# A change to a kernel

A Trainium2 kernel in raw Bass. Each change is traced through the code before it is run; then its result is given, and at the end why.

## The inputs

From the reference program:

~~~python
kernel_name = 'mk_decoder_preln_d1_seqx_r8_d22f24'
~~~

The reference program's inputs, by name, type and shape:

~~~text
x: float32 [16, 128, 256]
ctx_1024: float32 [16, 128, 128]
fside_BxSx2_0: float32 [16, 128, 2]
L0_attn_q_w: float32 [256, 256]
L0_attn_q_b: float32 [256]
L0_attn_k_w: float32 [16, 256]
L0_attn_k_b: float32 [16]
L0_attn_v_w: float32 [16, 256]
L0_attn_v_b: float32 [16]
L0_attn_o_w: float32 [256, 256]
L0_attn_o_b: float32 [256]
L0_xattn_Wq: float32 [256, 256]
L0_xattn_Wkv: float32 [128, 512]
L0_xattn_Wout: float32 [256, 256]
L0_xattn_bout: float32 [256]
L0_ffn_router_w: float32 [16, 256]
L0_ffn_w_gate: float32 [16, 256, 176]
L0_ffn_w_up: float32 [16, 256, 176]
L0_ffn_w_down: float32 [16, 176, 256]
L0_ffn_sh_gate: float32 [256, 704]
L0_ffn_sh_up: float32 [256, 704]
L0_ffn_sh_down: float32 [704, 256]
L0_ffn_sh_gate_w: float32 [256, 1]
~~~

## The kernel

This version passes the check below. Parts that the changes do not touch are left out, as marked.

~~~python
from contextlib import ExitStack
import concourse.bass as bass
from concourse import mybir
F32 = mybir.dt.float32
F32R = mybir.dt.float32r
BF16 = mybir.dt.bfloat16
ALU = mybir.AluOpType
ACT = mybir.ActivationFunctionType
AX = mybir.AxisListType
P = 128
NB = 16
D = 256
# ... lines 13 to 22 left out
VW = 32
STACK_DMAS = 6
NE, TOPK, FE = 16, 4, 176
NSH = 4
FH = (NE + NSH) * FE
TOK = NB * P
TT = 512
NT = TOK // TT
CA, CB = 5, 6
CG = CA + CB
UG = CG * NT
# ... lines 34 to 36 left out
LASTC = FH - (FH // P) * P
# ... lines 38 to 42 left out
def need(eng, sem, value):
    if isinstance(value, int) and value <= 0:
        return
    eng.wait_ge(sem, value)
# ... lines 47 to 58 left out
def prepare(nc, io, g, tmp):
    def sb(name, shape, dt=F32):
        return tmp.enter_context(nc.sbuf_tensor(name, shape, dt))
    def sem(name):
        return tmp.enter_context(nc.semaphore(name))
# ... lines 64 to 73 left out
    x, s1, mid, acc = g["x"], g["s1"], g["mid"], g["acc"]
    ident, nident, identb = g["ident"], g["nident"], g["identb"]
    w_in, row_in, pos_in, ob_in, wb_in = (sem(n) for n in ("w_in", "row_in", "pos_in", "ob_in", "wb_in"))
    cleared, built, consts = sem("cleared"), sem("built"), sem("consts")
    wT_done, wT_out, turned, trig_done = (sem(n) for n in ("wT_done", "wT_out", "turned", "trig_done"))
    rows_zero, permuted = sem("rows_zero"), sem("permuted")
    turned_row = sem("turned_row")
    with nc.Block() as block:
        @block.sync
        def _(sp):
            for i, name in enumerate(("q_w", "o_w")):
                sp.dma_start(qo_nat[:, i], io[name].rearrange("(r p) n -> p r n", p=P)).then_inc(w_in, 16)
            for i, name in enumerate(("k_w", "v_w", "router_w")):
                sp.dma_start(kvr_nat[0:UH, i], io[name]).then_inc(w_in, 16)
            sp.dma_start(kvr_nat[NE:NE + 1, 2], io["sh_gate_w"].rearrange("k n -> n k")).then_inc(w_in, 16)
            sp.dma_start(pos[:], io["pos"].rearrange("b p c -> p b c")).then_inc(pos_in, 16)
            for n in range(4):
                sp.dma_start(x[:, 4 * n:4 * n + 4, :], io["x"][4 * n:4 * n + 4].rearrange("b p d -> p b d")).then_inc(g["x_in"][min(n, 1)], 16)
            sp.dma_start(g["ob"][:, 0, :], io["o_b"].rearrange("(a n) -> a n", a=1).partition_broadcast(P)).then_inc(ob_in, 16)
            sp.dma_start(g["ob"][:, 1, :], io["bout"].rearrange("(a n) -> a n", a=1).partition_broadcast(P)).then_inc(ob_in, 16)
            sp.wait_ge(ob_in, 32)
# ... lines 95 to 110 left out
        def _(pool):
            nc.gpsimd.memset(bias_row[:], 0.0).then_inc(rows_zero, 1)
            nc.gpsimd.memset(ident[:], 0.0).then_inc(cleared, 1)
# ... lines 114 to 117 left out
            for t, v in ((ident, 1.0), (nident, -1.0)):
                nc.gpsimd.affine_select(out=t[:], in_=t[:], compare_op=ALU.not_equal, fill=v, base=0,
                                        pattern=[[-1, P]], channel_multiplier=1).then_inc(built, 1)
            nc.gpsimd.affine_select(out=g["mask_q"][:], in_=g["mask_q"][:], compare_op=ALU.is_ge, fill=MASKED, base=0,
                                    pattern=[[0, 4], [-1, P]], channel_multiplier=1).then_inc(built, 1)
            nc.gpsimd.affine_select(out=g["mask_k"][:], in_=g["mask_k"][:], compare_op=ALU.is_ge, fill=MASKED, base=0,
                                    pattern=[[0, 4], [1, P]], channel_multiplier=-1).then_inc(built, 1)
            pool.wait_ge(built, 1)
            nc.gpsimd.tensor_copy(identb[:], ident[:]).then_inc(built, 1)
# ... lines 127 to 132 left out
        def _(dve):
# ... lines 134 to 146 left out
            nc.vector.tensor_scalar(av[:, 0, :, :, 1], pos[:], FREQ1, None, ALU.mult).then_inc(turned, 1)
# ... lines 148 to 151 left out
            nc.vector.tensor_scalar(turns[:], af, 1 / (2 * 3.141592653589793), ROUND, ALU.mult, ALU.add).then_inc(turned, 1)
            dve.wait_ge(turned, 4)
            nc.vector.tensor_scalar(turns[:], turns[:], ROUND, None, ALU.subtract).then_inc(turned, 1)
# ... lines 155 to 157 left out
            nc.vector.scalar_tensor_tensor(a1, tf, -TWO_PI_HI, a1, ALU.mult, ALU.add).then_inc(turned, 1)
            dve.wait_ge(turned, 6)
            nc.vector.scalar_tensor_tensor(a1, tf, -TWO_PI_LO, a1, ALU.mult, ALU.add).then_inc(consts, 1)
# ... lines 161 to 170 left out
            for k in range(KC):
                for r in range(2):
                    nc.vector.tensor_copy(g["wqT"][:, k, :].rearrange("p (d h) -> p h d", h=UH)[:, 8 * r:8 * r + 8, :],
                                          s1[:, 0, P * (2 * k + r):P * (2 * k + r) + P].rearrange("p (h d) -> p h d", d=HD_A)).then_inc(wT_out, 1)
            dve.wait_ge(wT_done, 2)
            nc.vector.tensor_copy(g["woT"][:].rearrange("p k n -> p (k n)"), s1[:, 1, :]).then_inc(wT_out, 1)
# ... lines 177 to 181 left out
            nc.vector.tensor_copy(g["wr"][:], small[:, 2, :, 0:NE + 1]).then_inc(wT_out, 1)
# ... lines 183 to 205 left out
def self_attention(nc, g, tmp):
    def sb(name, shape, dt=F32):
        return tmp.enter_context(nc.sbuf_tensor(name, shape, dt))
    def sem(name):
        return tmp.enter_context(nc.semaphore(name))
    x, s1, s2, mid, acc = g["x"], g["s1"], g["s2"], g["mid"], g["acc"]
# ... lines 212 to 231 left out
    stack_in = [sem(f"stack_in{i}") for i in range(SLOTS)]
    mrow_in = [sem(f"mrow_in{i}") for i in range(SLOTS)]
    (init, ln_stats, ln_aggr, eps_done, rstd_done, xn_done, trx_done, xnT_done, proj_done, qkv_out, q_hi, q_split,
     k_hi, ks_done, ob_added, s1_done, max_done, mx_hi, mx_split, mT_done, mT_out, s2_done, exp_done, pv_done, sums_out, tb_done, rc_done,
     o_normed, trO_done, oT_done, out_done, x_added) = (sem("a_" + n) for n in (
# ... lines 237 to 239 left out
    AHEAD = 4
    LN_AHEAD = 5
    widened, tab_done, tab_out = sem("widened"), sem("tab_done"), sem("tab_out")
# ... lines 243 to 247 left out
    with nc.Block() as block:
        @block.sync
        def _(sp):
            def step(j, c):
                if valid(j, c + 3, NB):
                    b, s, r = at(j, c + 3)
                    sp.wait_ge(q_split, b + 1)
                    need(sp, s2_done, 2 * b - 6)
                    for row, part in ((0, qhi), (32, qhi), (64, qlo)):
                        for k in range(KC):
                            sp.dma_start(qs[row + 8 * k:row + 8 * k + 8, s].bitcast(F32),
                                         part[:, s % 2, k, :].bitcast(F32)).then_inc(stack_in[s], 16)
                if valid(j, c + 1, NB):
                    b, s, r = at(j, c + 1)
                    sp.wait_ge(mT_out, b + 1)
                    sp.dma_start(qs[MROW:MROW + 2, s].bitcast(F32), mT[:, s % 2, :].bitcast(F32)).then_inc(mrow_in[s], 16)
            steps(sp, step, -LN_AHEAD, 1, 2, NB)
        @block.gpsimd
        def _(pool):
            nc.gpsimd.memset(v[:], 1.0).then_inc(init, 1)
            def step(j, c):
                if valid(j, c + 3, NB):
# ... lines 270 to 275 left out
                    nc.gpsimd.tensor_tensor(qhi[:, p].rearrange("p k t -> p (k t)"), qf[:, p].rearrange("p k t -> p (k t)"), g["zero"][:, 0:1].broadcast_to([P, D]), ALU.add).then_inc(q_hi, 1)
                    pool.wait_ge(q_hi, b + 1)
                    nc.gpsimd.tensor_tensor(qlo[:, p], qf[:, p], qhi[:, p].bitcast(F32), ALU.subtract).then_inc(q_split, 1)
# ... lines 279 to 281 left out
                    nc.gpsimd.tensor_tensor(ks[0:96, s], kf[:, p], g["zero"][0:96, 0:1].broadcast_to([96, P]), ALU.add).then_inc(k_hi, 1)
# ... lines 283 to 294 left out
        def _(dve):
            nc.vector.memset(ks[:].bitcast(F32), 1.0).then_inc(init, 1)
            def step(j, c):
                moments, ahead, split, p1, done = (valid(j, c + d, NB) for d in (LN_AHEAD, AHEAD, 3, 2, -1))
# ... lines 299 to 302 left out
                done = done and not (isinstance(b0, int) and b0 < 0)
# ... lines 304 to 310 left out
                if ahead:
                    dve.wait_ge(rstd_done, b + 1)
                    need(dve, trx_done, b - 1)
                    nc.vector.tensor_scalar(xn[:, s % 2, :], x[:, b, :], mv[:, s, 0:1], rstd[:, s, 1:2],
                                            ALU.subtract, ALU.mult).then_inc(xn_done, 1)
                for n in tables(c):
                    need(dve, tab_done, n - 1)
                    for pair in range(2):
                        src = trig[:, n // 4, 4 * (n % 4):4 * (n % 4) + 4, :].unsqueeze(3).broadcast_to([P, 4, 4, UH])
                        nc.vector.tensor_scalar(wide[:, n % 2, :, 64 * pair:64 * pair + 64].rearrange("p b (f h) -> p b f h", h=UH), src,
                                                -1.0 if (n // 4, pair) == (0, 0) else 1.0, None, ALU.mult).then_inc(widened, 1)
# ... lines 322 to 326 left out
                if done:
# ... lines 328 to 332 left out
                    nc.vector.tensor_tensor(o[:, sl0 % 2, :].rearrange("p (g i d) -> p i g d", i=4, g=4), pv[:, :, :, 0:HD_A],
                                            rcv.unsqueeze(3).broadcast_to([P, 4, 4, HD_A]), ALU.mult).then_inc(o_normed, 1)
                row_max(1)
                if split:
                    b3, s3, _ = at(j, c + 3)
                    dve.wait_ge(k_hi, b3 + 1)
                    nc.vector.tensor_tensor(ks[32:64, s3], kf[32:64, s3 % 2], ks[32:64, s3].bitcast(F32), ALU.subtract).then_inc(ks_done, 1)
# ... lines 340 to 349 left out
                if p1:
# ... lines 351 to 354 left out
                    nc.vector.tensor_tensor(mxs[:, sl1 % 2, 1, :], mx[:], mxs[:, sl1 % 2, 0, :], ALU.subtract).then_inc(mx_split, 1)
            steps(dve, step, -LN_AHEAD, 1, 2, NB)
        @block.scalar
        def _(act):
            def step(j, c):
# ... lines 360 to 366 left out
                if valid(j, c - 1, NB):
# ... lines 368 to 370 left out
                    nc.scalar.copy(sums[:], acc[:]).then_inc(sums_out, 1)
                exps(0)
                if valid(j, c - 1, NB):
                    b, s, _ = at(j, c - 1)
                    act.wait_ge(trO_done, b + 1)
                    nc.scalar.copy(oT[:, s % 2].rearrange("p k t -> p (k t)"), mid[:, 0:D]).then_inc(oT_done, 1)
                if valid(j, c + 1, NB):
# ... lines 378 to 382 left out
                    nc.scalar.copy(mT[:, s % 2, :], acc[0:32, 384:512]).then_inc(mT_out, 1)
                exps(1)
                if valid(j, c + AHEAD, NB):
# ... lines 386 to 388 left out
                    nc.scalar.copy(xnT[:, p].rearrange("p k t -> p (k t)"), mid[:, 0:D]).then_inc(xnT_done, 1)
# ... lines 390 to 397 left out
                    nc.scalar.copy(v[:, s, 0:HD_A], mid[:, 384:400]).then_inc(qkv_out, 1)
                for n in tables(c):
                    act.wait_ge(tab_done, n + 1)
                    nc.scalar.copy(rope[:, n // 4, 4 * (n % 4):4 * (n % 4) + 4, :].rearrange("p b t -> p (b t)"),
                                   s2[:, n % 2, 0, :]).then_inc(tab_out, 1)
            steps(act, step, -LN_AHEAD, 1, 2, NB)
        @block.tensor
        def _(pe):
            def step(j, c):
# ... lines 407 to 410 left out
                ahead, p1, pm, p2, done = (valid(j, c + d, NB) for d in (AHEAD, 2, 1, 0, -1))
# ... lines 412 to 418 left out
                    nc.tensor.matmul(s1[:, n % 2, :], g["identb"][:], g["mask_q"][:], start=True, stop=False)
# ... lines 420 to 432 left out
                        nc.tensor.matmul(s2[:, u, q, :], g["identb"][:], g["mask_k"][:], start=True, stop=False)
# ... lines 434 to 436 left out
                def values(u):
# ... lines 438 to 443 left out
                    for q in range(2):
                        row = VW * (2 * u + q)
# ... lines 446 to 453 left out
                            last = nc.tensor.transpose(mid[:, P * k:P * k + P], xn[:, sl3 % 2, P * k:P * k + P], g["ident"][:])
# ... lines 455 to 459 left out
                            last = nc.tensor.transpose(s2[:, n % 2, 0, P * q:P * q + P], wide[:, n % 2, q, :], g["ident"][:])
# ... lines 461 to 481 left out
                        last = nc.tensor.transpose(acc[:, P * i:P * i + P], sums[:, P * i:P * i + P], g["ident"][:])
# ... lines 483 to 489 left out
                        last = nc.tensor.transpose(mid[:, P * k:P * k + P], o[:, sl0 % 2, P * k:P * k + P], g["ident"][:])
# ... lines 491 to 512 left out
def cross_attention(nc, io, g, tmp):
    def sb(name, shape, dt=F32):
        return tmp.enter_context(nc.sbuf_tensor(name, shape, dt))
    def sem(name):
        return tmp.enter_context(nc.semaphore(name))
    x, s1, s2, mid, acc = g["x"], g["s1"], g["s2"], g["mid"], g["acc"]
# ... lines 519 to 544 left out
    q_in = [sem(f"q_in{i}") for i in range(SLOTS)]
    k_in = [sem(f"k_in{i}") for i in range(SLOTS)]
    mrow_in = [sem(f"b_mrow_in{i}") for i in range(SLOTS)]
    ctx_in = [sem(f"ctx_in{i}") for i in range(2)]
    (init, ln_stats, ln_aggr, eps_done, rstd_done, xn_done, trx_done, xcT_done, qk_done, qk_swapped, qk_out, sin_done,
     turned, qk_hi, qk_lo, ob_added, v_done, v_out, s1_done, max_done, mx_hi, mx_split, mT_done, mT_out, s2_done, exp_done,
     q_spread_a, q_spread_p, k_spread_p, k_spread_v, sums_out, tb_done, pv_done, rc_done, o_normed, trO_done, oT_done, out_done, x_added) = (sem("b_s_" + n) for n in (
# ... lines 552 to 555 left out
    LN_AHEAD, PROJ_AHEAD, TURN_AHEAD, V_AHEAD = 7, 6, 5, 2
# ... lines 557 to 564 left out
    def k_spread_half(eng, ops, j, c, u, done):
# ... lines 566 to 570 left out
        ops.tensor_tensor(k_spread[:, s % 2, 8 * u:8 * u + 8, :].rearrange("p (n i) t -> p n i t", n=2),
                          kst[0:MROW, s, 2 * u:2 * u + 2, :].unsqueeze(2).broadcast_to([MROW, 2, 4, P]),
                          of_head[0:MROW].unsqueeze(1).unsqueeze(3).broadcast_to([MROW, 2, 4, P]), ALU.mult).then_inc(done, 1)
    with nc.Block() as block:
        @block.sync
        def _(sp):
            def stack(j, c, dst, w, parts, done):
# ... lines 578 to 580 left out
                sp.wait_ge(qk_lo, bt + 1)
                for n in range(TERMS):
                    sp.dma_start(dst[32 * n:32 * n + 32, s].bitcast(F32),
                                 parts[n][:, par, w, half, :].bitcast(F32)).then_inc(done[s], 16)
            def step(j, c):
# ... lines 586 to 590 left out
                if has(j, c + 1):
                    b, s, r = at(j, c + 1)
                    sp.wait_ge(mT_out, b + 1)
                    sp.dma_start(q_spread[MROW:MROW + 2, s % 2].bitcast(F32), mT[:, s % 2, :].bitcast(F32)).then_inc(mrow_in[s], 16)
                if c % 2 and has(j, c + LN_AHEAD):
                    b, p = batch(j, c + LN_AHEAD)
                    need(sp, trx_done, b - 1)
                    sp.dma_start(ctx[:, p, :], io["ctx"][b]).then_inc(ctx_in[p], 16)
# ... lines 599 to 604 left out
        def _(pool):
            nc.gpsimd.memset(v[:], 1.0).then_inc(init, 1)
            def step(j, c):
                if has(j, c + 1):
# ... lines 609 to 611 left out
                    nc.gpsimd.tensor_tensor(q_spread[0:MROW, s % 2, 8:16, :].rearrange("p (n i) t -> p n i t", n=2),
                                            qst[:, s, 2:4, :].unsqueeze(2).broadcast_to([MROW, 2, 4, P]),
                                            of_head[0:MROW].unsqueeze(1).unsqueeze(3).broadcast_to([MROW, 2, 4, P]), ALU.mult).then_inc(q_spread_p, 1)
                k_spread_half(pool, nc.gpsimd, j, c, 0, k_spread_p)
                if c % 2 == 0 and has(j, c + PROJ_AHEAD):
# ... lines 617 to 619 left out
                    nc.gpsimd.tensor_tensor(by_sin[:].rearrange("p (a t) -> p a t", a=4), swapped[:].rearrange("p (a t) -> p a t", a=4),
                                            g["rope"][:, 0, b, :].unsqueeze(1).broadcast_to([P, 4, P]), ALU.mult).then_inc(sin_done, 1)
                if c % 2 and has(j, c + TURN_AHEAD):
                    b, p = batch(j, c + TURN_AHEAD)
                    pool.wait_ge(qk_hi, b + 1)
                    nc.gpsimd.tensor_tensor(qklo[:, p].rearrange("p a b t -> p (a b t)"), by_cos[:],
                                            qkhi[:, p].rearrange("p a b t -> p (a b t)").bitcast(F32), ALU.subtract).then_inc(qk_lo, 1)
# ... lines 627 to 636 left out
        def _(dve):
            def step(j, c):
                even = c % 2 == 0
                b1, sl1, _ = at(j, c + 2)
                p1, done = has(j, c + 2), has(j, c - 1)
# ... lines 642 to 650 left out
                if done:
# ... lines 652 to 659 left out
                    nc.vector.tensor_tensor(o[:, par, P * half:P * half + P].rearrange("p (i g d) -> p i g d", i=4, g=4), pv[:, :, :, 0:HD_B],
                                            rcv.unsqueeze(3).broadcast_to([P, 4, 4, HD_B]), ALU.mult).then_inc(o_normed, 1)
# ... lines 662 to 681 left out
                if p1:
# ... lines 683 to 686 left out
                    nc.vector.tensor_tensor(mxs[:, sl1 % 2, 1, :], mx[:], mxs[:, sl1 % 2, 0, :], ALU.subtract).then_inc(mx_split, 1)
                k_spread_half(dve, nc.vector, j, c, 1, k_spread_v)
                if ln:
                    dve.wait_ge(rstd_done, b + 1)
                    need(dve, trx_done, b - 1)
                    nc.vector.tensor_scalar(xn[:, p, :], x[:, b, :], mv[:, p, 0:1], rstd[:, p, 1:2],
                                            ALU.subtract, ALU.mult).then_inc(xn_done, 1)
                if even and has(j, c + PROJ_AHEAD):
# ... lines 695 to 697 left out
                    nc.vector.tensor_tensor(by_cos[:].rearrange("p (a t) -> p a t", a=4), mid[:].rearrange("p (a t) -> p a t", a=4),
                                            g["rope"][:, 1, b, :].unsqueeze(1).broadcast_to([P, 4, P]), ALU.mult).then_inc(qk_out, 1)
            steps(dve, step, FIRST, ENTER, LOOPED, LAST)
        @block.scalar
        def _(act):
            def step(j, c):
                even = c % 2 == 0
                def exps(u):
                    if has(j, c):
# ... lines 707 to 709 left out
                        nc.scalar.activation(pt[:, u].rearrange("p h q -> p (h q)"), s2[:, u].rearrange("p a n -> p (a n)"),
# ... lines 711 to 722 left out
                if has(j, c - 1):
# ... lines 724 to 726 left out
                    nc.scalar.copy(sums[:], acc[:]).then_inc(sums_out, 1)
                if even and has(j, c + V_AHEAD):
                    b, p = batch(j, c + V_AHEAD)
                    act.wait_ge(v_done, b + 1)
                    if isinstance(b, int) and b == 0:
                        act.wait_ge(init, 1)
                    nc.scalar.copy(v[:, p, :, 0:HD_B], mid[:, 0:D].rearrange("p (h d) -> p h d", h=NH_B)).then_inc(v_out, 1)
# ... lines 734 to 736 left out
                if not even and has(j, c - 3) and has(j, c - 2):
                    b, p = batch(j, c - 3)
                    act.wait_ge(trO_done, b + 1)
                    nc.scalar.copy(oT[:, p].rearrange("p k t -> p (k t)"), mid[:, 0:D]).then_inc(oT_done, 1)
                if not even and has(j, c + TURN_AHEAD):
                    b, p = batch(j, c + TURN_AHEAD)
                    act.wait_ge(turned, b + 1)
                    if not (isinstance(b, int) and b < 2):
# ... lines 745 to 747 left out
                    nc.scalar.copy(qkhi[:, p].rearrange("p a b t -> p (a b t)"), by_cos[:]).then_inc(qk_hi, 1)
                if even and has(j, c + PROJ_AHEAD):
                    b, p = batch(j, c + PROJ_AHEAD)
                    act.wait_ge(trx_done, b + 1)
                    nc.scalar.copy(xcT[:, p].rearrange("p k t -> p (k t)"), mid[:, 0:3 * P]).then_inc(xcT_done, 1)
                spread_queries((0, 1) if even else (1,))
                if has(j, c + 1):
                    b, s, _ = at(j, c + 1)
                    act.wait_ge(mT_done, b + 1)
                    if not (isinstance(b, int) and b < 2):
                        _, s_2, r_2 = at(j, c - 1)
                        act.wait_ge(mrow_in[s_2], 16 * (r_2 + 1))
                    nc.scalar.copy(mT[:, s % 2, :], acc[0:32, 384:512]).then_inc(mT_out, 1)
                exps(1)
                spread_queries((2, 3))
                if even and has(j, c + PROJ_AHEAD):
# ... lines 764 to 766 left out
                    nc.scalar.copy(swapped[0:64, :], mid[64:P, :])
                    nc.scalar.copy(swapped[64:P, :], mid[0:64, :]).then_inc(qk_swapped, 1)
            steps(act, step, FIRST, ENTER, LOOPED, LAST)
        @block.tensor
        def _(pe):
            def step(j, c):
# ... lines 773 to 778 left out
                def scores(n):
# ... lines 780 to 787 left out
                    nc.tensor.matmul(s1[:, n % 2, :], qst[:, sl1, n, :], k_spread[:, sl1 % 2, 4 * n:4 * n + 4, :],
                                     start=True, stop=True).then_inc(s1_done, 1)
                def shifted(u):
# ... lines 791 to 798 left out
                    for q in range(2):
                        last = nc.tensor.matmul(s2[:, u, q, :], kst[:, sl2, 2 * u + q, :], q_spread[:, sl2 % 2, 8 * u + 4 * q:8 * u + 4 * q + 4, :],
                                                start=True, stop=True)
                    last.then_inc(s2_done, 1)
                def values(u, d):
# ... lines 804 to 814 left out
                    for h in range(8):
                        row, col = VW * (2 * u + h // 4), P * (h % 4)
                        head = UH * half + 4 * (h % 4) + 2 * u + h // 4
                        last = nc.tensor.matmul(acc[row:row + VW, col:col + P], v[:, par, head, :], pt[:, u, h, :],
# ... lines 819 to 835 left out
                if not odd and has(j, c + PROJ_AHEAD):
# ... lines 837 to 841 left out
                    for k in range(KC):
                        nc.tensor.transpose(mid[:, P * k:P * k + P], xn[:, p, P * k:P * k + P], g["ident"][:])
                    nc.tensor.transpose(mid[:, 2 * P:3 * P], ctx[:, p, :], g["ident"][:]).then_inc(trx_done, 1)
                scores(2)
                if odd and has(j, c - 3) and has(j, c - 2):
# ... lines 847 to 850 left out
                    for k in range(KC):
                        last = nc.tensor.transpose(mid[:, P * k:P * k + P], o[:, p, P * k:P * k + P], g["ident"][:])
                    last.then_inc(trO_done, 1)
                shifted(1)
                if has(j, c + 1):
                    pe.wait_ge(mx_split, b2 + 2)
                    need(pe, o_normed, b2)
                    if isinstance(b2, int) and b2 <= 0:
# ... lines 859 to 879 left out
def unit(j, c):
    if c >= UG:
        j, c = j + 1, c - UG
    if isinstance(j, int) and j == NG:
        t, q = divmod(c, CB)
        rows = LASTC if q == CB - 1 else P
        return NG, c, t, q, CG * NG + q, rows, q == 0, q == CB - 1
    if c < CA * NT:
        t, q = divmod(c, CA)
        return j, c, t, q, CG * j + q, P, q == 0, q == CA - 1
    t, q = divmod(c - CA * NT, CB)
    return j, c, t, CB + q, CG * j + CA + q, P, q == 0, q == CB - 1
def mixture(nc, io, g, out, tmp):
    def sb(name, shape, dt=F32):
# ... lines 894 to 918 stand in the diff
    BT = TT // P
    NR = NB // BT
    stats = sb("m_stats", [P, NB, 6])
    mv = sb("m_mv", [P, NB, 2])
    rstd = sb("m_rstd", [P, 2, NB])
    lg = sb("lg", [P, NB, NE])
    pr = sb("pr", [P, NB, NE + 4])
    rest = sb("rest", [P, NB, NE + 4])
# ... lines 927 to 933 stand in the diff
    xn = h[:].rearrange("p a (i d) -> p (a i) d", d=D)
    xf = sg
    lgT = prod
    hhi = sb("h_hi", [P, 4, TT], F32R)
    hlo = sb("h_lo", [P, 4, TT], F32R)
    def mix_steps(eng, step, last):
        for c in range(2):
            step(0, c)
        with eng.Fori(0, NG) as j:
            for c in range(2, UG + 2):
                step(j, c)
        for c in range(NG * UG + 2, last + 1):
            step(c // UG, c % UG) if c < (NG + 1) * UG else step(NG, c - NG * UG)
    def exists(j, c):
        return not isinstance(j, int) or 0 <= UG * j + c < NU
# ... lines 949 to 954 stand in the diff
        if 3 <= c <= 18 and c % 3 == 0:
            return CB + c // 3 - 1, c // 3 - 1, P
        if c >= 24 and c % 4 == 0 and c // 4 - 6 < CA:
            return c // 4 - 6, c // 4 - 6, P
        return None
    def split_count(j, c):
        if isinstance(j, int) and j == NG:
            return CG * NG + CB - 1
        return CG * j + (CA + c // 3 - 1 if c <= 18 else CG + c // 4 - 6)
    def raw_wait(eng, j, c):
        if isinstance(j, int) and j == NG:
            eng.wait_ge(raw_tail, 16)
        else:
            eng.wait_ge(raw_in, 16 * GROUP_DMAS * (2 * j + (2 if c <= 18 else 3)))
    with nc.Block() as block:
        @block.sync
        def _(sp):
            down = io["w_down"].rearrange("e i n -> (e i) n")
            def columns(e, n, lo, first, width):
                for w, name in enumerate(("w_gate", "w_up")):
# ... lines 975 to 980 stand in the diff
                columns(8 * j, 3, 0, 0, FE)
# ... lines 982 to 987 stand in the diff
                row += CA * P
                sp.dma_start(raw_d[:, 0:CB, :], down[row:row + CB * P, :].rearrange("(c p) n -> p c n", p=P)).then_inc(raw_in, 16)
            sp.wait_ge(w_lo, CG * NG)
            for w, name in enumerate(("sh_gate", "sh_up")):
                for k in range(KC):
                    for half in range(2):
                        cols = slice(2 * FE * half, 2 * FE * (half + 1))
                        sp.dma_start(raw_gu[:, w, k, cols], io[name][P * k:P * k + P, cols]).then_inc(raw_in, 16)
            sp.dma_start(raw_d[:, 0:CA, :], io["sh_down"][0:CA * P, :].rearrange("(c p) n -> p c n", p=P)).then_inc(raw_in, 16)
            sp.dma_start(raw_d[0:LASTC, CA, :], io["sh_down"][CA * P:NSH * FE, :]).then_inc(raw_tail, 16)
            for n in range(4):
                sp.wait_ge(x_final, 4 * n + 4)
                sp.dma_start(out[4 * n:4 * n + 4].rearrange("b p d -> p b d"), x[:, 4 * n:4 * n + 4, :]).then_inc(stored, 16)
            sp.wait_ge(stored, 64)
        @block.gpsimd
        def _(pool):
            def split_lo(slot, raw, rows, n):
                pool.wait_ge(w_hi, n + 1)
                nc.gpsimd.tensor_tensor(wgu[:, slot, :, :, 1, 0:rows].rearrange("p w k n -> p (w k) n"),
                                        raw_gu[:, :, :, P * raw:P * raw + rows].rearrange("p w k n -> p (w k) n"),
                                        wgu[:, slot, :, :, 0, 0:rows].rearrange("p w k n -> p (w k) n").bitcast(F32), ALU.subtract)
                nc.gpsimd.tensor_tensor(wd[0:rows, slot, 1, :], raw_d[0:rows, raw, :],
                                        wd[0:rows, slot, 0, :].bitcast(F32), ALU.subtract).then_inc(w_lo, 1)
            for n in range(NR):
                four = slice(BT * n, BT * n + BT)
                pool.wait_ge(ln_aggr, BT * n + BT)
# ... lines 1014 to 1027 stand in the diff
                split_lo(q, q, P, q)
            def step(j, c):
                u = UG * j + c
                if exists(j, c):
                    rows = unit(j, c)[5]
                    pool.wait_ge(h_hi, u + 1)
                    pool.wait_ge(down_done, u - 3 + FREE)
                    nc.gpsimd.tensor_tensor(hlo[0:rows, c % 4, :], h[0:rows, c % 2, :], hhi[0:rows, c % 4, :].bitcast(F32),
                                            ALU.subtract).then_inc(h_lo, 1)
                at = split_at(j, c)
                if at:
                    split_lo(*at, split_count(j, c))
            mix_steps(pool, step, NU - 1)
        @block.scalar
        def _(act):
            def split_hi(slot, raw, rows, n):
                nc.scalar.copy(wgu[:, slot, :, :, 0, 0:rows].rearrange("p w k n -> p (w k) n"),
                               raw_gu[:, :, :, P * raw:P * raw + rows].rearrange("p w k n -> p (w k) n"))
                nc.scalar.copy(wd[0:rows, slot, 0, :], raw_d[0:rows, raw, :]).then_inc(w_hi, 1)
            def logits_out(n):
                act.wait_ge(lgT_done, n + 1)
                need(act, logit_done, n)
                nc.scalar.copy(lgT[0:NE + 1, :], s2[0:NE + 1, 0, 0, :]).then_inc(lgT_out, 1)
            for n in range(NR):
                if n:
                    act.wait_ge(lgT_done, n)
                    act.wait_ge(x_lo, n)
                for a in range(2):
                    act.wait_ge(trx_done, 2 * n + a + 1)
                    src = s1[:, a, :].rearrange("p (i k t) -> p i k t", i=2, k=KC)
                    nc.scalar.copy(xf[:, :, 2 * P * a:2 * P * a + 2 * P].rearrange("p k (i t) -> p i k t", i=2), src).then_inc(x_full, 1)
                    nc.scalar.copy(xhi[:, :, TT * n + 2 * P * a:TT * n + 2 * P * a + 2 * P].rearrange("p k (i t) -> p i k t", i=2), src).then_inc(x_hi, 1)
                logits_out(n)
            act.wait_ge(raw_in, 16 * GROUP_DMAS)
            split_hi(0, 0, P, 0)
            act.wait_ge(r_dve, 2)
            nc.scalar.activation(pr[:, :, 0:NE], lg[:], ACT.Exp).then_inc(r_exp, 1)
            nc.scalar.activation(comb[:, :, NE], logits_ps[:, 0:NB * (NE + 1)].rearrange("p (b e) -> p b e", b=NB)[:, :, NE],
                                 ACT.Exp, scale=-1.0).then_inc(r_exp, 1)
            for q in range(1, CA):
# ... lines 1068 to 1074 stand in the diff
                    rows = unit(j, c)[5]
                    act.wait_ge(gate_done, u + 1)
                    need(act, prod_done, u - 1)
                    nc.scalar.activation(sg[0:rows, c % 2, :], s1[0:rows, c % 2, :], ACT.Silu).then_inc(silu_done, 1)
                jb, cb = back(j, c, 1)
                if exists(jb, cb):
                    rows = unit(jb, cb)[5]
# ... lines 1082 to 1087 stand in the diff
                    act.wait_ge(down_done, FREE + UG * j + (0 if c <= 18 else CA * NT))
                    split_hi(*at, None)
            mix_steps(act, step, NU)
        @block.vector
        def _(dve):
            nc.vector.memset(pr[:, :, NE:NE + 4], -1.0).then_inc(r_dve, 1)
            def moments(n):
                for b in range(BT * n, BT * n + BT):
                    nc.vector.bn_stats(stats[:, b, :], x[:, b, :]).then_inc(ln_stats, 1)
                dve.wait_ge(ln_stats, BT * n + BT)
                for b in range(BT * n, BT * n + BT):
                    nc.vector.bn_aggr(mv[:, b, :], stats[:, b, :]).then_inc(ln_aggr, 1)
            def normalised(n):
                dve.wait_ge(rstd_done, n + 1)
                need(dve, trx_done, 2 * n)
                for i in range(BT):
                    b = BT * n + i
                    last = nc.vector.tensor_scalar(xn[:, i, :], x[:, b, :], mv[:, b, 0:1], rstd[:, 1, b:b + 1], ALU.subtract, ALU.mult)
                last.then_inc(xn_done, 1)
            def lo_parts(n):
                dve.wait_ge(x_hi, 2 * n + 2)
                nc.vector.tensor_tensor(xlo[:, :, TT * n:TT * n + TT], xf[:], xhi[:, :, TT * n:TT * n + TT].bitcast(F32),
                                        ALU.subtract).then_inc(x_lo, 1)
            moments(0)
            for n in range(NR):
                if n + 1 < NR:
                    moments(n + 1)
                normalised(n)
# ... lines 1116 to 1124 stand in the diff
                ins.then_inc(r_dve, 1)
                dve.wait_ge(r_dve, made[0])
            lps = logits_ps[:, 0:NB * (NE + 1)].rearrange("p (b e) -> p b e", b=NB)[:, :, 0:NE]
            wide = lambda a: a.unsqueeze(2).broadcast_to([P, NB, NE])
            dve.wait_ge(logit_done, NR)
            nc.vector.tensor_reduce(red[:, 0, :], lps, AX.X, ALU.max).then_inc(ln_stats, 1)
            dve.wait_ge(ln_stats, NB + 1)
            then(nc.vector.tensor_tensor(lg[:], lps, wide(red[:, 0, :]), ALU.subtract))
            dve.wait_ge(r_exp, 1)
            then(nc.vector.tensor_reduce(red[:, 1, :], pr[:, :, 0:NE], AX.X, ALU.add))
            then(nc.vector.reciprocal(red[:, 1, :], red[:, 1, :]))
            then(nc.vector.tensor_tensor(pr[:, :, 0:NE], pr[:, :, 0:NE], wide(red[:, 1, :]), ALU.mult))
            for b in range(NB):
                last = nc.vector.max(out=top[:, b, :], in_=pr[:, b, 0:NE])
            then(last)
            then(nc.vector.memset(top[:, :, TOPK:8], -1.0))
            for b in range(NB):
                last = nc.vector.match_replace(out=rest[:, b, :], in_to_replace=top[:, b, :], in_values=pr[:, b, :], imm_value=0.0)
            then(last)
            then(nc.vector.tensor_tensor(comb[:, :, 0:NE], pr[:, :, 0:NE], rest[:, :, 0:NE], ALU.subtract))
            then(nc.vector.tensor_reduce(red[:, 2, :], comb[:, :, 0:NE], AX.X, ALU.add))
            then(nc.vector.tensor_scalar(red[:, 2, :], red[:, 2, :], 1e-9, None, ALU.max))
            then(nc.vector.reciprocal(red[:, 2, :], red[:, 2, :]))
            then(nc.vector.tensor_tensor(comb[:, :, 0:NE], comb[:, :, 0:NE], wide(red[:, 2, :]), ALU.mult))
# ... lines 1149 to 1163 stand in the diff
                    rows = unit(j, c)[5]
                    need(dve, h_done, u)
                    dve.wait_ge(silu_done, u + 1)
                    dve.wait_ge(up_done, u + 1)
# ... lines 1168 to 1174 stand in the diff
                    dve.wait_ge(down_done, UG * jb + cb + 1 + FREE)
                    nc.vector.tensor_tensor(y[:, :, TT * t:TT * t + TT], last2[:], y[:, :, TT * t:TT * t + TT], ALU.add).then_inc(y_added, 1)
            mix_steps(dve, step, NU + 1)
            for b in range(NB):
                dve.wait_ge(yt_done, b + 1)
                nc.vector.tensor_tensor(x[:, b, :], s1[:, b % 2, 0:D], x[:, b, :], ALU.add).then_inc(x_final, 1)
        def tiles(j, c):
            if isinstance(j, int) and j == NG:
                return 2 * NT * NG + c // CB
            return 2 * NT * j + (c // CA if c < CA * NT else NT + (c - CA * NT) // CB)
        @block.tensor
        def _(pe):
            def transposes(n):
                pe.wait_ge(xn_done, n + 1)
                need(pe, x_hi, 2 * n)
                for a in range(2):
                    for i in range(2):
                        for k in range(KC):
                            last = nc.tensor.transpose(s1[:, a, D * i + P * k:D * i + P * k + P], xn[:, 2 * a + i, P * k:P * k + P], ident[:])
                    last.then_inc(trx_done, 1)
            transposes(0)
            for n in range(NR):
                pe.wait_ge(x_full, 2 * n + 2)
                for k in range(KC):
                    last = nc.tensor.matmul(s2[0:NE + 1, 0, 0, :], g["wr"][:, k, :], xf[:, k, :], start=(k == 0), stop=(k == KC - 1))
                last.then_inc(lgT_done, 1)
                if n + 1 < NR:
                    transposes(n + 1)
                pe.wait_ge(lgT_out, n + 1)
                for i in range(BT):
                    col = (NE + 1) * (BT * n + i)
                    last = nc.tensor.transpose(logits_ps[:, col:col + NE + 1], lgT[0:NE + 1, P * i:P * i + P], ident[0:NE + 1, 0:NE + 1])
                last.then_inc(logit_done, 1)
            def comb_transposes():
                pe.wait_ge(comb_ready, 1)
# ... lines 1210 to 1219 stand in the diff
                nc.tensor.matmul(ps, w_hi_ap, m_hi, start=start, stop=False)
                nc.tensor.matmul(ps, w_hi_ap, m_lo, start=False, stop=False)
                return nc.tensor.matmul(ps, w_lo_ap, m_hi, start=False, stop=stop)
            def step(j, c):
                u = UG * j + c
                if exists(j, c):
                    gj, gc, t, slot, chunk, rows, first, last_of = unit(j, c)
                    pe.wait_ge(w_lo, chunk + 1)
                    toks = slice(TT * t, TT * t + TT)
                    need(pe, silu_done, u - 1)
                    for w, ps, done in ((0, s1[0:rows, c % 2, :], gate_done), (1, s2[0:rows, c % 2, 0, :], up_done)):
                        if w == 1:
                            need(pe, prod_done, u - 1)
# ... lines 1233 to 1244 stand in the diff
                    if first:
                        pe.wait_ge(y_added, tiles(gj, gc) + 1)
                    pe.wait_ge(h_lo, u - 1)
                    r = cb % 4
                    for m in range(2):
                        last = three(last2[:, m, :], wd[0:rows, slot, 0, P * m:P * m + P], wd[0:rows, slot, 1, P * m:P * m + P],
                                     hhi[0:rows, r, :], hlo[0:rows, r, :], first, last_of)
                    last.then_inc(down_done, 1)
            mix_steps(pe, step, NU + 1)
            pe.wait_ge(silu_done, NU)
            for b in range(NB):
                pe.wait_ge(y_added, (2 * NG + 1) * NT + 1)
                need(pe, x_final, b - 1)
                for m in range(2):
                    last = nc.tensor.transpose(s1[:, b % 2, P * m:P * m + P], y[:, m, P * b:P * b + P], ident[:])
                last.then_inc(yt_done, 1)
def build(nc, io, out):
    with ExitStack() as ctx:
        def sb(name, shape, dt=F32):
            return ctx.enter_context(nc.sbuf_tensor(name, shape, dt))
        g = {
            "x": sb("x_sb", [P, NB, D]),
            "ident": sb("ident", [P, P]), "nident": sb("nident", [P, P]), "identb": sb("identb", [P, P], BF16),
            "ln_eps": sb("ln_eps", [P, 4]), "ln_pow": sb("ln_pow", [P, 4]), "ones_row": sb("ones_row", [1, P]), "zero": sb("zero", [P, 4]),
            "wr": sb("wr", [P, KC, NE + 1]),
            "s1": ctx.enter_context(nc.psum_tensor("s1", [P, 2, 512], F32)),
            "s2": ctx.enter_context(nc.psum_tensor("s2", [P, 2, 2, 512], F32)),
            "x_in": [ctx.enter_context(nc.semaphore(n)) for n in ("first_x_in", "rest_x_in")],
        }
        last2 = ctx.enter_context(nc.psum_tensor("last2", [P, 2, 512], F32))
        g["last2"], g["mid"], g["acc"] = last2, last2[:, 0, :], last2[:, 1, :]
        with ExitStack() as att:
            def sa(name, shape, dt=F32):
                return att.enter_context(nc.sbuf_tensor(name, shape, dt))
# ... lines 1279 to 1304 left out
def kernel(**inputs):
# ... lines 1306 to 1311 left out
    for short, name in _INS:
        a = _np.ascontiguousarray(inputs[name])
        arrays[f"in_{short}"] = a
        io[short] = nc.dram_tensor(f"in_{short}", a.shape, _mybir.dt.from_np(a.dtype), kind="ExternalInput").ap()
    out = nc.dram_tensor("out_0", inputs["x"].shape, _mybir.dt.float32, kind="ExternalOutput").ap()
# ... lines 1317 to 1319 left out
~~~

## The check

Each version is built for the chip and then run in the instruction-level simulator with its race detector on. The run must end, and the outputs must be finite and agree with the reference within bounds. A version can fail by a data race, a semaphore race, a deadlock, NaN or inf, wrong values, a read of memory that it has not written, or a refusal by the build. The simulator fills memory that was never written with NaN and refuses most reads of bytes that still belong to an earlier tile.

## Change 1, to the kernel above

~~~diff
--- before.py
+++ after.py
@@ -894,25 +894,29 @@
         return tmp.enter_context(nc.sbuf_tensor(name, shape, dt))
     def sem(name):
         return tmp.enter_context(nc.semaphore(name))
-    x, ident, identb, s1, s2, last2 = g["x"], g["ident"], g["identb"], g["s1"], g["s2"], g["last2"]
+    x, ident, s1, s2, last2 = g["x"], g["ident"], g["s1"], g["s2"], g["last2"]
     NSLOT = 2 * CB
     xhi = sb("xhi", [P, KC, TOK], F32R)
     xlo = sb("xlo", [P, KC, TOK], F32R)
     y = sb("y", [P, 2, TOK])
-    combT = sb("combT", [96, TOK], BF16)
-    sel = sb("sel", [96, FH], BF16)
+    ROWS = NE + NSH
+    stored_weights = nc.dram_tensor("token_weights", [ROWS, TOK], F32, kind="Internal").ap()
+    combT = sb("combT", [ROWS, 2, TT])
+    per_row = sb("per_row", [P, 4, TT])
     wgu = sb("wgu", [P, NSLOT, 2, KC, 2, P], F32R)
     wd = sb("wd", [P, NSLOT, 2, D], F32R)
     raw_gu = sb("raw_gu", [P, 2, KC, RAW])
     raw_d = sb("raw_d", [P, CB, D])
     logits_ps, yT = last2[:, 1, :], last2
-    raw_in, sel_ok, w_hi, w_lo = sem("raw_in"), sem("sel_ok"), sem("w_hi"), sem("w_lo")
+    raw_in, w_hi, w_lo = sem("raw_in"), sem("w_hi"), sem("w_lo")
+    weights_stored = sem("weights_stored")
+    wide_in = [sem(f"wide_in{i}") for i in range(4)]
     (ln_stats, ln_aggr, eps_done, rstd_done, xn_done, trx_done, x_full, x_hi, x_lo, lgT_done, lgT_out, logit_done) = (sem("m_" + n) for n in (
         "ln_stats", "ln_aggr", "eps_done", "rstd_done", "xn_done", "trx_done", "x_full", "x_hi", "x_lo", "lgT_done", "lgT_out", "logit_done"))
     r_dve, r_exp, comb_trans, comb_out = sem("r_dve"), sem("r_exp"), sem("comb_trans"), sem("comb_out")
     (gate_done, up_done, silu_done, prod_done, h_done, h_hi, h_lo, down_done, y_added) = (sem("u_" + n) for n in (
         "gate_done", "up_done", "silu_done", "prod_done", "h_done", "h_hi", "h_lo", "down_done", "y_added"))
-    y_zero, yt_done, x_final, stored = sem("y_zero"), sem("yt_done"), sem("x_final"), sem("stored")
+    yt_done, x_final, stored = sem("yt_done"), sem("x_final"), sem("stored")
     comb_ready, raw_tail = sem("comb_ready"), sem("raw_tail")
     GROUP_DMAS = 9
     FREE = 4
@@ -927,7 +931,6 @@
     top = sb("top", [P, NB, 8])
     red = sb("red", [P, 4, NB])
     comb = sb("comb", [P, NB, NE + NSH])
-    c3 = sb("c3", [P, NB, 96], BF16)
     sg = sb("silu_gate", [P, 2, TT])
     prod = sb("prod", [P, TT])
     h = sb("h_full", [P, 2, TT])
@@ -949,6 +952,22 @@
     def back(j, c, n):
         c -= n
         return (j, c) if c >= 0 else (j - 1, c + UG)
+    def pieces(j, c):
+        slot, rows = unit(j, c)[3], unit(j, c)[5]
+        start = P * (slot if slot < CB else CA + slot - CB)
+        found, row = [], 0
+        while row < rows:
+            e = (start + row) // FE
+            end = min(rows, FE * (e + 1) - start)
+            found.append((row, end, e))
+            row = end
+        return found
+    def wide_loads(j, c):
+        if c >= UG:
+            j, c = j + 1, c - UG
+        def loads(g, last):
+            return sum(len(pieces(g, i)) for i in range(c % 4, last + 1, 4))
+        return loads(0, UG - 1) * j + loads(j if isinstance(j, int) else 0, c)
     def split_at(j, c):
         if isinstance(j, int) and j == NG:
             return (CB - 1, CB - 1, LASTC) if c == 2 else None
@@ -975,6 +994,10 @@
                     for k in range(KC):
                         sp.dma_start(raw_gu[:, w, k, lo:lo + n * width].rearrange("p (e i) -> p e i", e=n),
                                      io[name][e:e + n, P * k:P * k + P, first:first + width].rearrange("e p i -> p e i")).then_inc(raw_in, 16)
+            def store_weights():
+                for n in range(NT):
+                    sp.wait_ge(comb_out, n + 1)
+                    sp.dma_start(stored_weights[:, TT * n:TT * n + TT], combT[:, n % 2, :]).then_inc(weights_stored, 16)
             for j in range(NG):
                 need(sp, w_lo, CG * j)
                 cut = CA * P - 3 * FE
@@ -982,6 +1005,8 @@
                 columns(8 * j + 3, 1, 3 * FE, 0, cut)
                 row = CG * P * j
                 sp.dma_start(raw_d[:, 0:CA, :], down[row:row + CA * P, :].rearrange("(c p) n -> p c n", p=P)).then_inc(raw_in, 16)
+                if j == 0:
+                    store_weights()
                 sp.wait_ge(w_lo, CG * j + CA)
                 columns(8 * j + 3, 1, 0, cut, FE - cut)
                 columns(8 * j + 4, 4, FE - cut, 0, FE)
@@ -1014,14 +1039,6 @@
                 nc.gpsimd.tensor_tensor(rstd[:, 0, four], mv[:, four, 1], g["ln_eps"][:, 0:1].broadcast_to([P, BT]), ALU.add).then_inc(eps_done, 1)
                 pool.wait_ge(eps_done, n + 1)
                 nc.gpsimd.tensor_tensor(rstd[:, 1, four], rstd[:, 0, four], g["ln_pow"][:, 0:1].broadcast_to([P, BT]), ALU.pow).then_inc(rstd_done, 1)
-            nc.gpsimd.memset(c3[:], 0.0).then_inc(y_zero, 1)
-            nc.gpsimd.memset(sel[:], 1.0).then_inc(sel_ok, 1)
-            pool.wait_ge(sel_ok, 1)
-            nc.gpsimd.affine_select(out=sel[0:32], in_=sel[0:32], compare_op=ALU.is_ge, fill=0.0, base=0,
-                                    pattern=[[1, FH]], channel_multiplier=-FE).then_inc(sel_ok, 1)
-            pool.wait_ge(sel_ok, 2)
-            nc.gpsimd.affine_select(out=sel[0:32], in_=sel[0:32], compare_op=ALU.is_ge, fill=0.0, base=FE - 1,
-                                    pattern=[[-1, FH]], channel_multiplier=FE).then_inc(sel_ok, 1)
             nc.gpsimd.memset(y[:, 0], 0.0).then_inc(down_done, FREE)
             nc.gpsimd.memset(y[:, 1], 0.0).then_inc(y_added, 1)
             for q in range(CA):
@@ -1068,7 +1085,18 @@
                 split_hi(q, q, P, q)
             for n in range(4):
                 act.wait_ge(comb_trans, n + 1)
-                nc.scalar.copy(combT[:, TT * n:TT * n + TT], s2[0:96, n % 2, 1, 0:TT // 2].bitcast(BF16)).then_inc(comb_out, 1)
+                need(act, weights_stored, 16 * (n - 1))
+                nc.scalar.copy(combT[:, n % 2, :], s2[0:ROWS, n % 2, 1, :]).then_inc(comb_out, 1)
+            def spread_weights(j, c):
+                if exists(j, c):
+                    t = unit(j, c)[2]
+                    for first, last, e in pieces(j, c):
+                        row = e + 8 * (j + 1 if c >= UG else j)
+                        act.dma_start(per_row[first:last, c % 4, :],
+                                      stored_weights[bass.ds(row, 1), TT * t:TT * t + TT].partition_broadcast(last - first)).then_inc(wide_in[c % 4], 16)
+            act.wait_ge(weights_stored, 64)
+            for c in range(3):
+                spread_weights(0, c)
             def step(j, c):
                 u = UG * j + c
                 if exists(j, c):
@@ -1082,6 +1110,7 @@
                     act.wait_ge(h_done, u)
                     act.wait_ge(down_done, u - 4 + FREE)
                     nc.scalar.copy(hhi[0:rows, cb % 4, :], h[0:rows, cb % 2, :]).then_inc(h_hi, 1)
+                spread_weights(j, c + 3)
                 at = split_at(j, c)
                 if at:
                     raw_wait(act, j, c)
@@ -1116,9 +1145,6 @@
                 if n:
                     lo_parts(n - 1)
             lo_parts(NR - 1)
-            dve.wait_ge(sel_ok, 3)
-            nc.vector.tensor_copy(sel[32:64], sel[0:32]).then_inc(sel_ok, 1)
-            nc.vector.tensor_copy(sel[64:96], sel[0:32]).then_inc(sel_ok, 1)
             made = [1]
             def then(ins, *more):
                 made[0] += 1
@@ -1149,15 +1175,7 @@
             dve.wait_ge(r_exp, 2)
             then(nc.vector.tensor_scalar(red[:, 3, :], comb[:, :, NE], 1.0, None, ALU.add))
             then(nc.vector.reciprocal(red[:, 3, :], red[:, 3, :]))
-            then(nc.vector.tensor_copy(comb[:, :, NE:NE + NSH], red[:, 3, :].unsqueeze(2).broadcast_to([P, NB, NSH])))
-            dve.wait_ge(y_zero, 1)
-            for i in range(3):
-                part = nc.vector.tensor_copy(c3[:, :, 32 * i:32 * i + NE + NSH], comb[:])
-                if i == 2:
-                    part.then_inc(comb_ready, 1)
-                else:
-                    then(part)
-                    then(nc.vector.tensor_tensor(comb[:], comb[:], c3[:, :, 32 * i:32 * i + NE + NSH], ALU.subtract))
+            nc.vector.tensor_copy(comb[:, :, NE:NE + NSH], red[:, 3, :].unsqueeze(2).broadcast_to([P, NB, NSH])).then_inc(comb_ready, 1)
             def step(j, c):
                 u = UG * j + c
                 if exists(j, c):
@@ -1168,7 +1186,8 @@
                     nc.vector.tensor_tensor(prod[0:rows, :], s2[0:rows, c % 2, 0, :], sg[0:rows, c % 2, :], ALU.mult).then_inc(prod_done, 1)
                     dve.wait_ge(prod_done, u + 1)
                     need(dve, h_lo, u - 1)
-                    nc.vector.tensor_tensor(h[0:rows, c % 2, :], s2[0:rows, c % 2, 1, :], prod[0:rows, :], ALU.mult).then_inc(h_done, 1)
+                    dve.wait_ge(wide_in[c % 4], 16 * wide_loads(j, c))
+                    nc.vector.tensor_tensor(h[0:rows, c % 2, :], per_row[0:rows, c % 4, :], prod[0:rows, :], ALU.mult).then_inc(h_done, 1)
                 jb, cb = back(j, c, 2)
                 if exists(jb, cb) and unit(jb, cb)[7]:
                     gj, gc, t = unit(jb, cb)[0:3]
@@ -1210,10 +1229,8 @@
                 for n in range(4):
                     need(pe, comb_out, n - 1)
                     for q in range(4):
-                        last = nc.tensor.transpose(s2[0:96, n % 2, 1, 0:TT // 2].bitcast(BF16)[:, P * q:P * q + P], c3[:, 4 * n + q, :], identb[:])
+                        last = nc.tensor.transpose(s2[0:ROWS, n % 2, 1, P * q:P * q + P], comb[:, 4 * n + q, :], ident[:])
                     last.then_inc(comb_trans, 1)
-                pe.wait_ge(sel_ok, 5)
-                pe.wait_ge(comb_out, 4)
             pe.wait_ge(x_lo, NR)
             pe.wait_ge(x_hi, NB // 2)
             def three(ps, w_hi_ap, w_lo_ap, m_hi, m_lo, start, stop):
@@ -1233,12 +1250,9 @@
                         for k in range(KC):
                             last = three(ps, wgu[:, slot, w, k, 0, 0:rows], wgu[:, slot, w, k, 1, 0:rows], xhi[:, k, toks], xlo[:, k, toks],
                                          k == 0, k == KC - 1)
-                        if w == 0:
-                            last.then_inc(gate_done, 1)
+                        last.then_inc(done, 1)
                     if isinstance(u, int) and u == 0:
                         comb_transposes()
-                    need(pe, h_done, u - 1)
-                    nc.tensor.matmul(s2[0:rows, c % 2, 1, :], sel[:, bass.ds(P * chunk, rows)], combT[:, toks], start=True, stop=True).then_inc(up_done, 1)
                 jb, cb = back(j, c, 2)
                 if exists(jb, cb):
                     gj, gc, t, slot, chunk, rows, first, last_of = unit(jb, cb)
~~~

### Trace

1. Hunks, in order.
   - Declarations: `identb`, `sel`, `c3`, `sel_ok` and `y_zero` go. `combT` becomes F32 [20, 2, 512]. New are `per_row` [128, 4, 512], the DRAM tensor `stored_weights` [20, 2048], `weights_stored` and `wide_in[0..3]`.
   - Helpers: `pieces` and `wide_loads`.
   - SP: `store_weights` makes four stores, for j == 0.
   - Pool: building of `sel` and `c3` goes.
   - ACT: `combT[:, n % 2]` copies with a wait on `weights_stored`; `spread_weights` DMAs.
   - DVE: the `c3` split goes; h now reads `per_row` and waits on `wide_in`.
   - PE: F32 transposes of `comb`; the `sel` matmul and its waits go; `up_done` moves to the up matmul.

2. Space. Removed per partition: 4096 (`combT`) + 7040 (`sel`) + 3072 (`c3`) = 14208 bytes. Added: 4096 + 8192 = 12288. SBUF use falls.

3. `pieces`. Slots 0..4 start at 128*slot; slots 6..11 start at 128*(5+slot-6). The eleven chunks give 1408 = 8*176 rows. The tail has 5*128 + 64 = 704 = 4*176. Group 0, slot 1 covers rows 128..255 and splits into (0,48,e0) and (48,128,e1). The DRAM row is e + 8*j, at most 3 + 16 = 19. All of `per_row[0:rows]` is covered, so h reads no unwritten bytes.

4. Do loop seams break the row or the count? With j == 1 symbolic, c+3 reaches 48, so `unit` takes j+1 and local c 0..4 in group layout. That gives t = 0, slot = c, rows 128, the same as the tail layout for those five. `row` uses `j + 1 if c >= UG`, hence 16 + e. `wide_loads` shifts likewise. UG = 44 is a multiple of 4, so residues hold across groups, and `loads(0, UG - 1) * j` counts complete groups. In the tail `loads(NG, c)` uses tail pieces. Counts agree with issues.

5. `wide_in` with two units in flight? Loads for unit u+3 use slot (u-1)%4 and are issued in ACT step u after `act.wait_ge(h_done, u)`, meaning h of unit u-1 is finished. That h already waited for `16 * wide_loads`, so its loads had all landed. Step 0 fills fresh slot 3. At any time one unit's pieces are outstanding per semaphore and the wait asks for their full total. Both the slot reuse and the count close.

6. PE. The old `need(pe, h_done, u - 1)` guarded s2 plane 1, which no unit writes now. Plane 0 is guarded by `need(pe, prod_done, u - 1)`. `last.then_inc(done, 1)` raises `gate_done` and `up_done` on the final matmul of each. Transposes write s2[0:20, n % 2, 1] after `need(pe, comb_out, n - 1)`, so n = 2 waits for copy 0. Inputs are [128, 20] F32 with F32 `ident`: legal. `comb_ready` now sits on the last `comb` write; earlier DVE ones are closed by `then`, which waits on `r_dve`. `prod` is still reused only after `need(dve, h_done, u)`. Both SBUF inputs of h start at partition 0.

7. Does the new SP wait lock? SP reaches `store_weights` after issuing all nine loads of the first half, which is what ACT's `raw_in` wait needs. PE unit 0 needs `w_lo` 1, then `comb_ready`; the comb copies on ACT follow `split_hi` 1..4, which need only those loads. The second group's loads come later and nothing in the copies needs them. No cycle appears.

8. DRAM read after write. ACT waits `weights_stored` 64 before any spread. All four stores sum to exactly 64, so every byte has landed.

9. `combT` reuse. The lines are:
   - SP: `sp.wait_ge(comb_out, n + 1)`, then the store of `combT[:, n % 2, :]` with `.then_inc(weights_stored, 16)`.
   - ACT: `need(act, weights_stored, 16 * (n - 1))`, then the copy into `combT[:, n % 2, :]`.

   For n = 0 and 1 the values are -16 and 0, so there is no wait. ACT copies 0 and 1 back to back as PE allows, raising `comb_out` to 1 and then 2. SP issues store 0 at 1 and store 1 at 2. Nothing makes SP wait for store 0 before issuing store 1.

10. At n = 2 ACT waits for 16, meant as "store 0 has read half 0". Does anything keep store 1's increments out of that 16? ACT's own path to n = 2 passes `comb_trans` 3, which PE raises after `comb_out` 1; that concerns copies, not stores. So stores 0 and 1 may both be in flight. The Trainium skill's DMA page says a DMA's increments come one per engine as each finishes, that completion is not FIFO per issuing engine, and that two DMAs in flight on one semaphore can let a wait pass early. For instance, eight increments from each store give 16 while store 0 still has shares unread. Sharing the SP queue does not order them.

11. At n = 3 the wait is 32 with stores 0, 1 and 2 possibly outstanding: store 0's 16 plus parts of 1 and 2 can meet it, while copy 3 overwrites half 1 that store 1 reads. So two waits can be met by increments other than the intended ones, and the data consequence is a copy over a half still being read. Elsewhere the printed code avoids this pattern: `stack_in`, `mrow_in` and `ctx_in` are per slot, x loads use two semaphores, `stored` is waited at its total.

12. Weighing. Row arithmetic, `wide_in`, PSUM and the numerics close; the fp32 weights replace a three-part sum. The open place is `weights_stored` at 16 and 32. The structural fault is a wait that either of two unordered stores can satisfy, present from the first pass; overwriting `combT` follows from it and depends on timing. The forecast is a semaphore race, with a data race on `combT` as the second form. Some doubt remains over whether the detector treats stores from one queue as ordered.

Verdict before the run: it fails with a semaphore race (chance of passing: 21 in 100).

### Result

The version failed with a semaphore race.

~~~text
SemaphoreRace: Activation (I-5734) waits for semaphore $216 weights_stored >= 16, which can be met by SP (I-5218) (incremented it to 16) and also by SP (I-5220) (incremented it to 32): on hardware the wait may pass after either.
~~~

## Trying a fix

Steps 9 and 10 found it: the Activation wait `weights_stored >= 16` (I-5734) guards the third copy into `combT`. SP's I-5218, reaching 16, fits store 0, and I-5220, reaching 32, fits store 1, issued with no wait on store 0. Each store must wait for its predecessors' total, which also cures step 11's wait for 32.

~~~diff
--- before.py
+++ after.py
@@ -998,4 +998,5 @@
                 for n in range(NT):
                     sp.wait_ge(comb_out, n + 1)
+                    need(sp, weights_stored, 16 * n)
                     sp.dma_start(stored_weights[:, TT * n:TT * n + TT], combT[:, n % 2, :]).then_inc(weights_stored, 16)
             for j in range(NG):
~~~

Store n now starts only after all 16 * n earlier increments. An increment beyond 16 or 32 is therefore ordered after those that the ACT wait counts, and the final 64 is unchanged. SP waits only for stores already issued, so no cycle is added, and no space is used. The counts of `wide_in` and the reuse of `per_row` hold on recounting. The remaining risk is a later fault that the early stop hid, in the symbolic row loads or left-out lines. Chance of passing: 88 in 100.

The patched version passed the check.

The run confirms that the added wait removes the semaphore race; the patched version was not run on a chip. It cures the fault but orders more than needed. "Each store must wait for its predecessors' total" is too strong: one semaphore per half of `combT` would also close it. What it gives up is overlap between the four stores, such as stores 0 and 1 on different halves. Even with one semaphore the wait for 48 before store 3 is not needed: store 3 is issued after `comb_out` 4, which ACT raises only after its waits for 16 and 32, and ACT's last wait counts all 64.

## Why change 1 failed

The rule comes from the message and from the Trainium skill's DMA page: completion is not FIFO per issuing engine, and with two DMAs in flight on one semaphore a count below their total does not tell which has landed. Before the change each copy filled its own columns of a `combT` of full `TOK` width, and no DMA read it.

By the skill page a chip could be harmed: copy 2 may overwrite `combT` half 0 before store 0 has read it (not run).

The trace in hindsight. The forecast before the first run was right, and steps 9 and 10 decided it. Recounted, -16, 0, 16, 32 and the total 64 hold, as do 14208 and 12288 bytes, 1408 = 8*176 and 704 = 4*176. The result settles step 12's doubt: two stores issued from SP are not taken as ordered. The wait for 32 in step 11 has the same shape; the message names only 16. The patched version keeps the `wide_in` scheme of steps 4 and 5 unchanged, and it passed. The trace's second form, the overwrite of `combT`, is removed there by the same added wait.

To carry over. When several DMAs raise one semaphore and a wait asks for less than their total, check that every increment that the wait does not count is ordered after the wait, or after the increments that it counts; issue from one queue does not give that order.
